# A change to a kernel

A Trainium2 kernel in raw Bass. Each change is traced through the code before it is run; then its result is given, and at the end why.

## The inputs

From the reference program:

~~~python
kernel_name = 'mk_seq_preln_d1_jaxref_r8_2a67a3'
~~~

The reference program's inputs, by name, type and shape:

~~~text
L0_attn_x: float32 [1, 2048, 128]
L0_attn_Wq: float32 [128, 128]
L0_attn_bq: float32 [128]
L0_attn_Wk: float32 [128, 128]
L0_attn_bk: float32 [128]
L0_attn_Wv: float32 [128, 128]
L0_attn_bv: float32 [128]
L0_attn_Wo: float32 [128, 128]
L0_attn_bo: float32 [128]
L0_attn_decay_params: float32 [16, 2]
L0_attn_mix_weights: float32 [16, 2]
L0_ffn_Wr: float32 [128, 8]
L0_ffn_br: float32 [8]
L0_ffn_W1: float32 [8, 128, 512]
L0_ffn_b1: float32 [8, 512]
L0_ffn_W2: float32 [8, 512, 128]
L0_ffn_b2: float32 [8, 128]
~~~

## The kernel

This version passes the check below. Parts that the changes do not touch are left out, as marked.

~~~python
from contextlib import ExitStack
import numpy as np
import concourse.bass as bass
from concourse import mybir
ALU = mybir.AluOpType
ACT = mybir.ActivationFunctionType
AX = mybir.AxisListType
F32 = mybir.dt.float32
BF16 = mybir.dt.bfloat16
F16 = mybir.dt.float16
F32R = mybir.dt.float32r
P = 128
S = 2048
E = 128
H, D, N = 16, 8, 2
T = S // P
QB = 512
NB = S // QB
BT = QB // P
X, F = 8, 512
FC = F // P
EPS = 1e-5
TOP_P = 0.8
WIDTHS = (1024, 512, 256, 128)
LV = len(WIDTHS)
V = LV + 1
ROWS = N * D
PAIRS = ((0, 0), (0, 1), (0, 2), (1, 0), (1, 1), (2, 0))
RUNS = ((0, 3), (3, 2), (5, 1))
KR = len(PAIRS) * ROWS
SH = KR + 3
ASLOTS, BSLOTS, PSLOTS = 3, 3, 6
U = 3
STEPS_IN_LOOP = 12
GROUP = 4
LAG = 3
EARLY = 1
AHEAD = 20
BUILD_ORDER = (V - 1,) + tuple(range(LV))
POOL_LINKS = 2 + N
UNITS = T * NB
BUILD_TICKS = (("base", (15,)), ("factor", (17, 21, 23, 25)), ("high", (27, 29, 31, 37, 39)),
               ("middle", (41, 43, 45, 47, 53)), ("powers", (59,)))
MAXIMA_SUMS = 2
def block_pieces(own, other, tile):
    if own != other:
        v = 0 if own // 2 != other // 2 else 1
        return [(v, 0, QB)]
    a = tile % BT
    return [(2, 256 * (1 - a // 2), 256), (3, 128 * (a ^ 1), 128), (V - 1, 128 * a, 128)]
def key_order(block):
    diag = [BT * block + a for a in range(BT)]
    rest = [j for j in range(T) if j // BT != block]
    out = []
    for a in range(BT):
        out += [diag[a]] + rest[3 * a:3 * a + 3]
    return out
def diagonals(n):
    return sum(key_order(u // T)[u % T] // BT == u // T for u in range(n))
def build_program(nc, a, out):
    ctx = ExitStack()
    with ctx:
        def sb(name, shape, dt=F32):
            return ctx.enter_context(nc.sbuf_tensor(name, shape, dt))
        def sem(name):
            return ctx.enter_context(nc.semaphore(name))
        xn = sb("xn", [P, T, E])
        ident = sb("ident", [P, P])
# ... lines 69 to 72 left out
        cols = sb("cols", [P, 8])
        wqk = sb("wqk", [P, H, 2 * ROWS])
# ... lines 75 to 81 left out
        mixt = sb("mixt", [P, H, 1 + N])
        mixh = sb("mixh", [P, 1 + N])
# ... lines 84 to 86 left out
        wst = sb("wst", [P, 2 * ROWS])
        masks = sb("masks", [P, U, P])
        maske = sb("maske", [P, 2, P])
        vals = sb("vals", [P, T, H, D])
        vh = sb("vh", [P, U, T, 32])
# ... lines 92 to 98 left out
        with ExitStack() as attention:
            def attn(name, shape, dt=F32):
                return attention.enter_context(nc.sbuf_tensor(name, shape, dt))
# ... lines 102 to 114 left out
        xL = sb("xL", [P, S], F32R)
# ... lines 116 to 118 left out
        xH = sb("xH", [P, S], F32R)
        SA = [ctx.enter_context(nc.psum_tensor(f"SA{i}", [P, QB], F32)) for i in range(ASLOTS)]
        SB = [ctx.enter_context(nc.psum_tensor(f"SB{i}", [P, QB], F32)) for i in range(BSLOTS)]
        PV = ctx.enter_context(nc.psum_tensor("PV", [P, QB], F32))
        MISC = ctx.enter_context(nc.psum_tensor("MISC", [P, QB], F32))
        in_x = [sem(f"in_x{i}") for i in range(NB)]
        in_c = sem("in_c")
# ... lines 126 to 128 left out
        ones_set = sem("ones_set")
# ... lines 130 to 132 left out
        normed = sem("normed")
        transposed = sem("transposed")
        xT_ready = sem("xT_ready")
        v_made = sem("v_made")
        v_ready = sem("v_ready")
        small = sem("small")
        small_act = sem("small_act")
        tables = sem("tables")
        wst_ready = sem("wst_ready")
        base_made = sem("base_made")
        base_ready = sem("base_ready")
        fac_ready = sem("fac_ready")
        maske_ready = sem("maske_ready")
        xs_ready = sem("xs_ready")
        high_ready = sem("high_ready")
        rest_ready = sem("rest_ready")
        middle_ready = sem("middle_ready")
        pool_chain = sem("pool_chain")
        parts_ready = sem("parts_ready")
        mask_ready = sem("mask_ready")
        staged = [sem(f"staged{s}") for s in range(U)]
        shifted = [sem(f"shifted{s}") for s in range(U)]
        a_made = sem("a_made")
        a_free = sem("a_free")
        a_masked = sem("a_masked")
        b_plain = sem("b_plain")
        b_raw = sem("b_raw")
# ... lines 160 to 162 left out
        pv_used = sem("pv_used")
# ... lines 164 to 171 left out
        x1_in, small_in, w1_in, w2_in = sem("x1_in"), sem("small_in"), sem("w1_in"), sem("w2_in")
        oT_made, oT_ready = sem("oT_made"), sem("oT_ready")
        wo_made, x1_ready = sem("wo_made"), sem("x1_ready")
        x1_biased = sem("x1_biased")
        lg_ready = sem("lg_ready")
        rt_made, rt_step, rt_act = sem("rt_made"), sem("rt_step"), sem("rt_act")
        gT_made, gT_ready = sem("gT_made"), sem("gT_ready")
        g_out = sem("g_out")
        g_in = [sem(f"g_in{i}") for i in range(NB * 2)]
        xL_ready = sem("xL_ready")
        w_rounded, w_split = sem("w_rounded"), sem("w_split")
        up_made = sem("up_made")
        up_out = sem("up_out")
        up_scaled = sem("up_scaled")
        h_high = sem("h_high")
        h_ready = sem("h_ready")
        h_free = sem("h_free")
        y_out, yT_made, y_done, stored = sem("y_out"), sem("yT_made"), sem("y_done"), sem("stored")
        n_consts = 8 * 16
        class Turn:
            def __init__(self, eng, index, value):
                self.eng, self.index, self.value = eng, index, value
        def count_turns(it, per_turn, n):
            if it is None:
                return n
            it.eng.reg_add(it.value, it.index * per_turn, n)
            return it.value
        def count(it, per_head, n):
            return count_turns(it, U * per_head, n)
        def apart(eng):
            eng.sem_inc(passed, 1)
        def head(it, k):
            return k if it is None else it.index * U + k
        def gathered(it, k):
            n = 16 * 2 * len(RUNS) * NB
            return count_turns(it, n, (k // U + 1) * n)
        def shifts(it, k):
            n = 16 * LV * NB
            return count_turns(it, n, (k // U + 1) * n)
        def turns(eng, body):
            value = eng.alloc_register("wait_value")
            with eng.Fori(0, STEPS_IN_LOOP // U) as index:
                body(Turn(eng, index, value), range(U))
            body(None, range(STEPS_IN_LOOP, H))
        def builds(it, k):
            return it is not None or k + U < H
# ... lines 218 to 243 left out
        def widen(ap, n):
            return ap.unsqueeze(2).broadcast_to([P, T, n])
# ... lines 246 to 248 left out
        FW = X * F
        x = f2[:, 0:T * E].rearrange("p (t e) -> p t e", e=E)
        x1 = vals[:].rearrange("p t h d -> p t (h d)")
# ... lines 252 to 259 left out
        wrv = f1[:, o1 + 32:o1 + 40]
# ... lines 261 to 263 left out
        lg = f1[:, o1 + 320:o1 + 448].rearrange("p (t x) -> p t x", x=X)
        gate = f1[:, o1 + 448:o1 + 576].rearrange("p (t x) -> p t x", x=X)
        rt1 = f1[:, o1 + 576:o1 + 592]
        rt2 = f1[:, o1 + 592:o1 + 608]
        cum = f1[:, o1 + 608:o1 + 736].rearrange("p (t x) -> p t x", x=X)
        eq0 = f1[:, o1 + 736:o1 + 864].rearrange("p (t x) -> p t x", x=X)
        oz = 2 * X * QB
        big1 = f0[:, oz:oz + T * X * X].rearrange("p (t a b) -> p t a b", a=X, b=X)
        big2 = f2[:, oz:oz + T * X * X].rearrange("p (t a b) -> p t a b", a=X, b=X)
        gateT = xn[:].rearrange("p t e -> p (t e)")
        free = parts[:].rearrange("p a v q -> p (a v q)").bitcast(F32)
        up = [free[:, 0:QB], free[:, QB:2 * QB], pvs[:, 0, :], pvs[:, 1, :]]
        hH, hL = ([hidden[:, part, i, :] for i in range(4)] for part in range(2))
        yT = probs[:, 2:2 + NB, :]
        block = ctx.enter_context(nc.Block())
        @block.sync
        def _(sp):
            for i in range(NB):
                sp.dma_start(x[:, BT * i:BT * (i + 1), :],
                             a["x"][QB * i:QB * (i + 1), :].rearrange("(t p) e -> p t e", p=P)).then_inc(in_x[i], 16)
            for dst, name in ((cols, "c_cols"), (dec, "dec"), (mixw, "mix"), (bqk, "bqk")):
                sp.dma_start(dst[:], a[name]).then_inc(in_t, 16)
            for dst, name in ((ident, "c_ident"), (wqk, "wqk"), (wv, "wv"), (bvo, "bvo"), (dist, "c_dist"),
                              (absd, "c_absd"), (groups, "c_groups"), (wo, "wo")):
                sp.dma_start(dst[:], a[name]).then_inc(in_c, 16)
            for s in range(U):
                sp.dma_start(stage[s][KR:P, 1], a["c_rest"]).then_inc(in_rest, 16)
            for s in range(U):
                if s == U - 1:
                    sp.wait_ge(normed, T)
                sp.dma_start(stage[s][SH:P, 0], a["c_rest"][SH - KR:]).then_inc(in_rest, 16)
            def gather(it, k):
                s = k % U
                sp.wait_ge(parts_ready, count(it, V, V * (k + 1)))
                for c, n in RUNS:
                    for side in range(2):
                        for i in range(NB):
                            p0 = 2 * ROWS * i + ROWS * side
                            src = parts[p0:p0 + ROWS, 0:n, :, :] if side else \
                                parts[p0:p0 + ROWS, PAIRS[c][0]:PAIRS[c][0] + 1, :, :].broadcast_to([ROWS, n, V, QB])
                            sp.dma_start(stage[s][ROWS * c:ROWS * (c + n), side, i, :, :],
                                         src).then_inc(staged[s], 16)
            def maxima_rows(it, k):
                s = k % U
                sp.wait_ge(nmT_ready, count(it, 1, k + 1))
                apart(sp)
                for i in range(NB):
                    for v in range(LV):
                        sp.dma_start(stage[s][KR:SH, 0, i, v, :], nmT[3 * BT * i:3 * BT * (i + 1), :])\
                            .then_inc(shifted[s], 16)
# ... lines 314 to 316 left out
            def turn(it, heads):
                for k in heads:
                    if it is not None or k + 1 < H:
                        maxima_rows(it, k + 1)
                    sp.wait_ge(exp_done, count(it, UNITS, UNITS * (k + 1) + BSLOTS))
                    apart(sp)
                    if builds(it, k):
                        gather(it, k + U)
                    if it is None and k == H - U:
                        sp.wait_ge(mask_ready, 2 * H)
                        sp.dma_start(x1, a["x"].rearrange("(t p) e -> p t e", p=P)).then_inc(x1_in, 16)
                        for dst, name, s in ((wrv, "wr", small_in), (brv, "br", small_in), (b1v, "b1", small_in),
                                             (b2v, "b2", small_in), (tiev, "c_tie", small_in), (w1, "w1", w1_in),
                                             (w2, "w2", w2_in)):
                            sp.dma_start(dst, a[name]).then_inc(s, 16)
            turns(sp, turn)
            sp.wait_ge(gT_ready, 4)
            sp.dma_start(a["scratch"], gateT[0:X, :]).then_inc(g_out, 16)
            sp.wait_ge(g_out, 16)
            for i in range(NB):
                if i >= 2:
                    sp.wait_ge(up_scaled, X * FC * (i - 1))
                for part, (e0, e1) in enumerate(((0, FIRST_GATES), (FIRST_GATES, X))):
                    sp.dma_start(gates[i][:, e0:e1, :], a["scratch"][e0:e1, QB * i:QB * (i + 1)].unsqueeze(0)
                                 .broadcast_to([P, e1 - e0, QB])).then_inc(g_in[2 * i + part], 16)
            for i in range(NB):
                sp.wait_ge(y_done, i + 1)
                sp.dma_start(out[QB * i:QB * (i + 1), :].rearrange("(t p) e -> p t e", p=P),
                             x1[:, BT * i:BT * (i + 1), :]).then_inc(stored, 16)
            sp.wait_ge(stored, 16 * NB)
        @block.gpsimd
        def _(pool):
            pool.memset(vh[:], 0.0).then_inc(ones_set, 1)
            pool.wait_ge(ones_set, 1)
            pool.memset(vh[:, :, :, D:D + 1], 1.0).then_inc(ones_set, 1)
            pool.sem_inc(o_ready, 1)
            pool.wait_ge(in_c, n_consts)
            pool.wait_ge(tables, 1)
            pool.wait_ge(v_ready, NB)
            def build(it, k):
                hd = head(it, k)
                done = [0]
                def link(ins):
                    done[0] += 1
                    ins.then_inc(pool_chain, 1)
                    pool.wait_ge(pool_chain, count(it, POOL_LINKS, POOL_LINKS * k + done[0]))
                if it is not None or k >= 1:
                    pool.wait_ge(base_made, count(it, 1, k))
                apart(pool)
                pool.tensor_copy(wst[:], wqk[:, bass.ds(hd, 1), :]).then_inc(wst_ready, 1)
                pool.wait_ge(base_ready, count(it, 1, k + 1))
                link(pool.tensor_copy(mixh[:], mixt[:, bass.ds(hd, 1), :]))
                if it is not None or k >= 1:
                    pool.wait_ge(parts_ready, count(it, V, V * k))
                apart(pool)
                pool.tensor_scalar(xs[:, V - 1, :], base[:], cols[:, 2:3], None, ALU.mult).then_inc(xs_ready, 1)
                link(pool.tensor_scalar(base[:], base[:], mixh[:, 0:1], None, ALU.mult))
                for v in range(LV):
                    pool.wait_ge(fac_ready, count(it, LV, LV * k + v + 1))
                    pool.tensor_tensor(xs[:, v, :], xs[:, v, :], base[:], ALU.mult).then_inc(xs_ready, 1)
                for n, v in enumerate(BUILD_ORDER):
                    pool.wait_ge(high_ready, count(it, V, V * k + n + 1))
                    pool.tensor_tensor(xs[:, v], xs[:, v], parts[:, 0, v], ALU.subtract).then_inc(rest_ready, 1)
                for n, v in enumerate(BUILD_ORDER):
                    pool.wait_ge(middle_ready, count(it, V, V * k + n + 1))
                    pool.tensor_tensor(parts[:, 2, v], xs[:, v], parts[:, 1, v], ALU.subtract)\
                        .then_inc(parts_ready, 1)
                pool.wait_ge(maske_ready, count(it, 1, k + 1))
                for n in range(N):
                    apart(pool)
                    link(pool.tensor_scalar(maske[:, n, :], maske[:, n, :], mixh[:, n + 1:n + 2], None, ALU.mult))
                if it is not None or k >= U:
                    pool.wait_ge(pv_used, count(it, UNITS, UNITS * (k - U + 1) + PSLOTS))
                pool.tensor_tensor(masks[:, k % U, :], maske[:, 0, :], maske[:, 1, :], ALU.add).then_inc(mask_ready, 1)
                pool.tensor_copy(vh[:, k % U, :, 0:D], x1[:, :, bass.ds(hd * D, D)]).then_inc(mask_ready, 1)
            for h in range(U):
                build(None, h)
            def output(it, k):
                hd = head(it, k)
                pool.wait_ge(rz_ready, count(it, 1, k + 1))
                pool.tensor_tensor(
                    xn[:, :, bass.ds(hd * D, D)], ou[:, :, 0:D],
                    widen(rz[:], D), ALU.mult).then_inc(o_ready, 1)
            def turn(it, heads):
                for k in heads:
                    if builds(it, k):
                        build(it, k + U)
                    output(it, k)
                    if it is None and k == H - 2:
                        pool.wait_ge(x1_in, 16)
                        pool.tensor_tensor(x1, x1, bvo[:, 1:2, :].broadcast_to([P, T, E]), ALU.add)\
                            .then_inc(x1_biased, 1)
            turns(pool, turn)
            for n, (whole, high, low) in enumerate(((w1, w1h, w1l), (w2, w2h, w2l))):
                pool.wait_ge(w_rounded, n + 1)
                pool.tensor_tensor(low, whole, high.bitcast(F32), ALU.subtract).then_inc(w_split, 1)
            for g in range(NB * X * FC):
                pool.wait_ge(h_high, g + 1)
                pool.tensor_tensor(hL[g % 4], up[g % 4], hH[g % 4].bitcast(F32), ALU.subtract).then_inc(h_ready, 1)
        @block.scalar
        def _(act):
# ... lines 418 to 423 left out
            act.wait_ge(bn_done, 2 * T)
            act.activation(rstd[:], mv[:, :, 1], ACT.Sqrt, bias=cols[:, 4:5]).then_inc(sqrt_done, 1)
            for g in range(NB):
                act.wait_ge(transposed, g + 1)
                act.activation(xT[:, QB * g:QB * (g + 1)], (MISC, PV)[g % 2][:, :], ACT.Copy).then_inc(xT_ready, 1)
            act.wait_ge(tables, 1)
            def build(it, k):
                hd = head(it, k)
                act.wait_ge(base_made, count(it, 1, k + 1))
                if it is not None or k >= 1:
                    act.wait_ge(xs_ready, count(it, V, V * k))
                act.activation(base[:], MISC[:, :], ACT.Identity, bias=bqk[:, bass.ds(hd, 1)],
                               scale=cols[:, 0:1]).then_inc(base_ready, 1)
            def factor(it, k, v):
                if v == 0 and (it is not None or k >= 1):
                    act.wait_ge(parts_ready, count(it, V, V * k))
                act.activation(xs[:, v, :], dist[:, QB * v:QB * (v + 1)], ACT.Exp,
                               scale=dec[:, bass.ds(head(it, k), 1)]).then_inc(fac_ready, 1)
            def high(it, k, v):
                act.wait_ge(xs_ready, count(it, V, V * k + v + 1))
                if v == 0 and (it is not None or k >= 1):
                    act.wait_ge(staged[(k - 1) % U], gathered(it, k - 1))
                act.activation(parts[:, 0, BUILD_ORDER[v], :], xs[:, BUILD_ORDER[v], :], ACT.Copy).then_inc(high_ready, 1)
            def middle(it, k, v):
                act.wait_ge(rest_ready, count(it, V, V * k + v + 1))
                act.activation(parts[:, 1, BUILD_ORDER[v], :], xs[:, BUILD_ORDER[v], :], ACT.Copy)\
                    .then_inc(middle_ready, 1)
            def powers(it, k):
                if it is not None or k >= 1:
                    act.wait_ge(mask_ready, count(it, 2, 2 * k))
                act.activation(maske[:, 0, :], absd[:], ACT.Exp, scale=dec[:, bass.ds(head(it, k) * 2 + H, 1)])
                act.activation(maske[:, 1, :], absd[:], ACT.Exp,
                               scale=dec[:, bass.ds(head(it, k) * 2 + (H + 1), 1)]).then_inc(maske_ready, 1)
            for h in range(U):
                build(None, h)
# ... lines 459 to 465 left out
            def turn(it, heads):
                units = [(k, n) for k in heads for n in range(UNITS)]
                for u in range(0, len(units), GROUP):
                    units[u], units[u + 1] = units[u + 1], units[u]
                for u, (k, n) in enumerate(units):
                    i, r = divmod(n, T)
                    if r % GROUP == 0:
                        act.wait_ge(b_diag, count(it, T, T * k + diagonals(n) + 1))
                    else:
                        act.wait_ge(b_plain, count(it, UNITS - T, (UNITS - T) * k + n - diagonals(n) + 1))
                    if r == LAG + 1 and u > T:
                        evacuate(it, *((k, i - 1) if i else (k - 1, NB - 1)))
                    act.wait_ge(pv_used, count(it, UNITS, k * UNITS + n + 1))
                    act.activation(probs[:, (k * UNITS + n) % PSLOTS, :], SB[(k * UNITS + n) % BSLOTS][:, :],
                                   ACT.Exp).then_inc(exp_done, 1)
                    if builds(it, k):
                        for task, when in BUILD_TICKS:
                            if n in when:
                                tasks = {"base": build, "factor": factor, "high": high, "middle": middle,
                                         "powers": powers}
                                which = (when.index(n),) if len(when) > 1 else ()
                                tasks[task](it, k + U, *which)
                evacuate(it, heads[-1], NB - 1)
            def evacuate(it, k, i):
                act.wait_ge(pv_used, count(it, UNITS, k * UNITS + T * (i + 1) + PSLOTS))
                act.wait_ge(pvs_free, count(it, NB, k * NB + i + 1))
                act.activation(pvs[:, i % 2, :], PV[:, :], ACT.Copy).then_inc(pv_out, 1)
            turns(act, turn)
            for g in range(NB):
                act.wait_ge(oT_made, g + 1)
                act.activation(xT[:, QB * g:QB * (g + 1)], SA[g % 2][:, :], ACT.Copy).then_inc(oT_ready, 1)
            act.wait_ge(w1_in, 16)
            act.activation(w1h, w1, ACT.Copy).then_inc(w_rounded, 1)
            act.wait_ge(bn_done, 4 * T)
            act.activation(rstd[:], mv[:, :, 1], ACT.Sqrt, bias=cols[:, 4:5]).then_inc(sqrt_done, 1)
            for g in range(NB):
                act.wait_ge(transposed, NB + g + 1)
                act.activation(xH[:, QB * g:QB * (g + 1)], SA[g % 2][:, :], ACT.Copy)\
                    .then_inc(xT_ready, 1)
            act.wait_ge(rt_step, 2)
            act.activation(lg[:], lg[:], ACT.Exp).then_inc(rt_act, 1)
            act.wait_ge(w2_in, 16)
            act.activation(w2h, w2, ACT.Copy).then_inc(w_rounded, 1)
            for g in range(NB):
                act.wait_ge(gT_made, g + 1)
                act.activation(gateT[0:X, QB * g:QB * (g + 1)], SB[g % 2][0:X, :], ACT.Copy).then_inc(gT_ready, 1)
            def high_part(g):
                act.wait_ge(up_scaled, g + 1)
                if g >= 4:
                    act.wait_ge(h_free, g - 3)
                act.activation(hH[g % 4], up[g % 4], ACT.Copy).then_inc(h_high, 1)
            def y_copy(i):
                act.wait_ge(h_free, X * FC * (i + 1))
                act.activation(yT[:, i, :], (PV, MISC)[i % 2][:, :], ACT.Copy).then_inc(y_out, 1)
            for g in range(NB * X * FC):
                i, u = divmod(g, X * FC)
                e, c = divmod(u, FC)
                act.wait_ge(up_made, g + 1)
                if g >= 4:
                    act.wait_ge(h_ready, g - 3)
                act.activation(up[g % 4], SA[g % 3][:, :], ACT.Relu, bias=b1v[:, e, c:c + 1]).then_inc(up_out, 1)
                if g >= 1:
                    high_part(g - 1)
# ... lines 529 to 533 left out
        def _(pe):
            pe.sem_inc(pv_used, PSLOTS)
            pe.sem_inc(pvs_free, 2)
            pe.wait_ge(in_c, n_consts)
            for g in range(NB):
                pe.wait_ge(normed, BT * (g + 1))
                if g >= 2:
                    pe.wait_ge(xT_ready, g - 1)
                for t in range(BT):
                    mm = pe.transpose((MISC, PV)[g % 2][:, P * t:P * (t + 1)], xn[:, BT * g + t, :], ident[:])
                mm.then_inc(transposed, 1)
            for g in range(NB):
                pe.wait_ge(xT_ready, g + 1)
                for t in range(BT):
                    c = BT * g + t
                    mm = pe.matmul((SA[0], SA[1], SA[2], SB[0])[g][:, P * t:P * (t + 1)], xT[:, P * c:P * (c + 1)],
                                   wv[:], start=True, stop=True, skip_group_check=True)
                mm.then_inc(v_made, 1)
            def base_product(it, k):
                pe.wait_ge(wst_ready, count(it, 1, k + 1))
                for i in range(NB):
                    mm = pe.matmul(MISC[32 * i:32 * (i + 1), :], wst[:], xT[:, QB * i:QB * (i + 1)],
                                   start=True, stop=True, skip_group_check=True)
                mm.then_inc(base_made, 1)
            pe.wait_ge(xT_ready, NB)
            base_product(None, 0)
            def rows(s, used, side, v, token, n):
                c0 = token % QB
                return stage[s][0:used, side, token // QB, v, c0:c0 + n]
            def a_unit(it, k, n):
                i, b = divmod(n, NB)
                s = k % U
                g = (k * UNITS + n)
                pe.wait_ge(a_free, count(it, UNITS, g + 1))
                bank = SA[g % ASLOTS]
                for v, c0, cn in block_pieces(i // BT, b, i):
                    mm = pe.matmul(bank[:, c0:c0 + cn], rows(s, KR, 0, v, P * i, P),
                                   rows(s, KR, 1, v, QB * b + c0, cn),
                                   start=True, stop=True, skip_group_check=True)
                mm.then_inc(a_made, 1)
            def maxima(it, k):
                pe.wait_ge(nm_step, count(it, 5, 5 * (k + 1)))
                apart(pe)
                pe.transpose(MISC[:, :].bitcast(BF16)[0:3 * T, 0:P], nmp[:].rearrange("p b a t -> p (b a t)"), identb[:])\
                  .then_inc(nmT_made, 1)
# ... lines 579 to 592 left out
            def turn(it, heads):
                for what, k, n in timeline(it, heads):
# ... lines 595 to 609 left out
                    elif what == "shift":
# ... lines 611 to 615 left out
                        pe.matmul(SB[(k * UNITS + n) % BSLOTS][:, c0:c0 + P], stage[s][KR:SH, 1, 0, 0, 0:P],
                                  stage[s][KR:SH, 0, i, 0, c0:c0 + P], start=False, stop=True,
                                  skip_group_check=True).then_inc(b_diag, 1)
                    elif what == "a":
                        m = n + AHEAD
# ... lines 621 to 630 left out
                    elif what == "pv":
                        i, r = divmod(GROUP * n, T)
                        if n == 0:
                            pe.wait_ge(mask_ready, count(it, 2, 2 * (k + 1)))
                        if r == 0:
                            pe.wait_ge(pv_out, count(it, NB, k * NB + i + 1))
                        pe.wait_ge(exp_done, count(it, UNITS, k * UNITS + GROUP * (n + 1) + BSLOTS))
                        for c in range(GROUP):
                            pe.matmul(PV[32 * c:32 * (c + 1), :], vh[:, s, key_order(i)[r + c], :],
                                      probs[:, (k * UNITS + GROUP * n + c) % PSLOTS, :],
                                      start=(r == 0), stop=(r == T - GROUP), skip_group_check=True)\
                                .then_inc(pv_used, 1)
                    elif what == "sum":
                        i, t = divmod(n, BT)
                        if t == 0:
                            pe.wait_ge(pv_out, count(it, NB, k * NB + i + 2))
                            pe.wait_ge(ou_step, count(it, NB, NB * k + i + 1))
                            if i == 0 and builds(it, k):
                                pe.wait_ge(base_ready, count(it, 1, k + U + 1))
                            if i == MAXIMA_SUMS and (it is not None or k + 1 < H):
                                pe.wait_ge(nmT_ready, count(it, 1, k + 2))
                        mm = pe.matmul(MISC[:, (D + 1) * t:(D + 1) * (t + 1)], pvs[:, i % 2, P * t:P * (t + 1)],
                                       groups[:], start=True, stop=True, skip_group_check=True)
                        if t == BT - 1:
                            mm.then_inc(pvs_free, 1)
            turns(pe, turn)
            pe.wait_ge(o_ready, H + 1)
            for g in range(NB):
                if g >= 2:
                    pe.wait_ge(oT_ready, g - 1)
                for t in range(BT):
                    mm = pe.transpose(SA[g % 2][:, P * t:P * (t + 1)], xn[:, BT * g + t, :], ident[:])
                mm.then_inc(oT_made, 1)
            for g in range(NB):
                pe.wait_ge(oT_ready, g + 1)
                if g >= 2:
                    pe.wait_ge(x1_ready, g - 1)
                for t in range(BT):
                    c = BT * g + t
                    mm = pe.matmul(SB[g % 2][:, P * t:P * (t + 1)], xT[:, P * c:P * (c + 1)], wo[:],
                                   start=True, stop=True, skip_group_check=True)
                mm.then_inc(wo_made, 1)
            for g in range(NB):
                pe.wait_ge(normed, T + BT * (g + 1))
                if g >= 2:
                    pe.wait_ge(xL_ready, g - 1)
                for t in range(BT):
                    mm = pe.transpose(SA[g % 2][:, P * t:P * (t + 1)], xn[:, BT * g + t, :], ident[:])
                mm.then_inc(transposed, 1)
            pe.wait_ge(xL_ready, NB)
            pe.wait_ge(small_in, 16 * 5)
            for t in range(T):
                for low, part in enumerate((xH, xL)):
                    mm = pe.matmul(SA[2][:, X * t:X * (t + 1)], part[:, P * t:P * (t + 1)].bitcast(F32), wrv,
                                   start=not low, stop=bool(low), skip_group_check=True)
            mm.then_inc(rt_made, 1)
            pe.wait_ge(rt_step, RT_STEPS)
            for g in range(NB):
                if g >= 2:
                    pe.wait_ge(gT_ready, g - 1)
                for t in range(BT):
                    mm = pe.transpose(SB[g % 2][0:X, P * t:P * (t + 1)], gate[:, BT * g + t, :], ident[:])
                mm.then_inc(gT_made, 1)
            total = NB * X * FC
            def split_product(bank, w_parts, x_parts, start, stop):
                for n, (w, x) in enumerate(((0, 0), (0, 1), (1, 0))):
                    mm = pe.matmul(bank[:, :], w_parts[w], x_parts[x],
                                   start=start and n == 0, stop=stop and n == 2, skip_group_check=True)
                return mm
            def up_product(g):
                i, u = divmod(g, X * FC)
                e, c = divmod(u, FC)
                if g == 0:
                    pe.wait_ge(w_split, 1)
                if g >= 3:
                    pe.wait_ge(up_out, g - 2)
                chunk, block = slice(P * c, P * (c + 1)), slice(QB * i, QB * (i + 1))
                split_product(SA[g % 3], (w1h[:, e, chunk], w1l[:, e, chunk]), (xH[:, block], xL[:, block]),
                              True, True).then_inc(up_made, 1)
            def down_product(g):
                i, u = divmod(g, X * FC)
                e, c = divmod(u, FC)
                bank = (PV, MISC)[i % 2]
                if g == 0:
                    pe.wait_ge(w_split, 2)
                if u == 0:
                    if i >= 2:
                        pe.wait_ge(y_out, i - 1)
                    pe.wait_ge(gT_ready, NB)
                    pe.matmul(bank[:, :], b2v, gateT[0:X, QB * i:QB * (i + 1)], start=True, stop=False,
                              skip_group_check=True)
                pe.wait_ge(h_ready, g + 1)
                split_product(bank, (w2h[:, e, c, :], w2l[:, e, c, :]), (hH[g % 4], hL[g % 4]),
                              False, u == X * FC - 1).then_inc(h_free, 1)
            def y_transposes(i):
                pe.wait_ge(y_out, i + 1)
                if i >= 2:
                    pe.wait_ge(y_done, i - 1)
                for t in range(BT):
                    mm = pe.transpose(SB[i % 2][:, P * t:P * (t + 1)], yT[:, i, P * t:P * (t + 1)], ident[:])
                mm.then_inc(yT_made, 1)
            for g in range(total + DOWN_LAG):
                if g < total:
                    up_product(g)
                if g >= DOWN_LAG:
                    down_product(g - DOWN_LAG)
                    if (g - DOWN_LAG) % (X * FC) == 5 and g > X * FC:
                        y_transposes((g - DOWN_LAG) // (X * FC) - 1)
            y_transposes(NB - 1)
        @block.vector
        def _(dve):
            dve.sem_inc(a_free, ASLOTS)
            dve.sem_inc(ou_step, 1)
            def step_of(s, count, ins):
                count[0] += 1
                ins.then_inc(s, 1)
                dve.wait_ge(s, count[0])
            for g in range(NB):
# ... lines 749 to 768 left out
            def statistics(src, g):
                for t in range(BT * g, BT * (g + 1)):
                    dve.bn_stats(stats[:, t, :], src[:, t, :]).then_inc(bn_done, 1)
            def normalise(src, part):
                dve.wait_ge(bn_done, 2 * T * part + T)
                for t in range(T):
                    dve.bn_aggr(mv[:, t, :], stats[:, t, :]).then_inc(bn_done, 1)
                dve.wait_ge(sqrt_done, part + 1)
                dve.reciprocal(rstd[:], rstd[:]).then_inc(rstd_ready, 1)
                dve.wait_ge(rstd_ready, part + 1)
                for t in range(T):
                    dve.tensor_scalar(xn[:, t, :], src[:, t, :], mv[:, t, 0:1], rstd[:, t:t + 1],
                                      ALU.subtract, ALU.mult).then_inc(normed, 1)
            normalise(x, 0)
            dve.wait_ge(in_c, n_consts)
            dve.tensor_copy(identb[:], ident[:])
            for g in range(NB):
                dve.wait_ge(v_made, g + 1)
                bank = (SA[0], SA[1], SA[2], SB[0])[g]
                for t in range(BT):
                    ins = dve.tensor_tensor(vals[:, BT * g + t, :, :].rearrange("p h d -> p (h d)"),
                                            bank[:, P * t:P * (t + 1)], bvo[:, 0, :], ALU.add)
                ins.then_inc(v_ready, 1)
            def a_max(it, k, n):
                i, b = divmod(n, NB)
                g = k * UNITS + n
                bank = SA[g % ASLOTS]
                dve.wait_ge(a_made, count(it, UNITS, g + 1))
                if b == i // BT:
                    if n == 0:
                        dve.wait_ge(mask_ready, count(it, 2, 2 * (k + 1)))
                    tile = bank[:, P * (i % BT):P * (i % BT + 1)]
                    dve.tensor_tensor(tile, tile, masks[:, k % U, :], ALU.mult).then_inc(a_masked, 1)
                    dve.wait_ge(a_masked, count(it, T, k * T + i + 1))
                dve.tensor_reduce(mx[:, n:n + 1], bank[:, :], AX.X, ALU.max).then_inc(a_free, 1)
            def finish(it, k):
                c = [0]
                def link(ins):
                    c[0] += 1
                    ins.then_inc(nm_step, 1)
                    dve.wait_ge(nm_step, count(it, 5, 5 * k + c[0]))
                dve.wait_ge(a_free, count(it, UNITS, (k + 1) * UNITS + ASLOTS))
# ... lines 811 to 817 left out
            def maxima_out(it, k):
                dve.wait_ge(nmT_made, count(it, 1, k + 1))
                if it is not None or k >= 1:
                    dve.wait_ge(shifted[(k - 1) % U], shifts(it, k - 1))
                dve.tensor_copy(nmT[:], MISC[:, :].bitcast(BF16)[0:3 * T, 0:P]).then_inc(nmT_ready, 1)
            def first_maxima():
                for n in range(UNITS):
                    a_max(None, 0, n)
                finish(None, 0)
                maxima_out(None, 0)
                for n in range(AHEAD):
                    a_max(None, 1, n)
            first_maxima()
            def mask(it, k, n):
                i, r = divmod(n, T)
                j = key_order(i)[r]
                if j // BT != i:
                    return
                c0 = P * (j % BT)
                tile = SB[(k * UNITS + n) % BSLOTS][:, c0:c0 + P]
                dve.wait_ge(b_raw, count(it, T, k * T + diagonals(n) + 1))
                dve.tensor_tensor(tile, tile, masks[:, k % U, :], ALU.mult).then_inc(b_masked, 1)
            def turn(it, heads):
                units = [(k, n) for k in heads for n in range(UNITS)]
                order = timeline(it, heads)
                for u in range(EARLY):
                    mask(it, *units[u])
                for what, k, n in order:
                    if what == "b":
                        u = (k - heads[0]) * UNITS + n + EARLY
                        if u < len(units):
                            mask(it, *units[u])
                    elif what == "a":
                        m = n + AHEAD
                        a_max(it, k + 1 + m // UNITS, m % UNITS)
                        if m == UNITS - 1:
                            finish(it, k + 1)
                    elif what == "maxima":
                        maxima_out(it, k + 1)
                    elif what == "sum" and n % BT == BT - 1:
                        i = n // BT
                        dve.wait_ge(pvs_free, count(it, NB, k * NB + i + 3))
                        if i == 0:
                            dve.wait_ge(o_ready, count(it, 1, k + 1))
                        dve.tensor_copy(ou[:, BT * i:BT * (i + 1), :],
                                        MISC[:, 0:BT * (D + 1)].rearrange("p (t d) -> p t d", t=BT))\
                            .then_inc(ou_step, 1)
                        if i == NB - 1:
                            dve.wait_ge(ou_step, count(it, NB, NB * (k + 1) + 1))
                            dve.reciprocal(rz[:], ou[:, :, D]).then_inc(rz_ready, 1)
# ... lines 868 to 871 left out
                rows = x1[:, BT * g:BT * (g + 1), :]
                dve.tensor_tensor(rows, rows, SB[g % 2][:, :].rearrange("p (t e) -> p t e", e=E), ALU.add)\
                   .then_inc(x1_ready, 1)
                dve.wait_ge(x1_ready, g + 1)
                statistics(x1, g)
            normalise(x1, 1)
            for g in range(NB):
                block = slice(QB * g, QB * (g + 1))
                dve.wait_ge(xT_ready, NB + g + 1)
                dve.tensor_tensor(xL[:, block], SA[g % 2][:, :], xH[:, block].bitcast(F32), ALU.subtract)\
                    .then_inc(xL_ready, 1)
            c = [0]
            def link(ins):
                step_of(rt_step, c, ins)
            dve.wait_ge(rt_made, 1)
            dve.wait_ge(small_in, 16 * 5)
            dve.tensor_tensor(lg[:], SA[2][:, 0:T * X].rearrange("p (t x) -> p t x", x=X),
                              brv.unsqueeze(1).broadcast_to([P, T, X]), ALU.add).then_inc(lg_ready, 1)
            dve.wait_ge(lg_ready, 1)
            link(dve.tensor_reduce(rt1, lg[:], AX.X, ALU.max))
            link(dve.tensor_tensor(lg[:], lg[:], widen(rt1, X), ALU.subtract))
            dve.wait_ge(rt_act, 1)
            link(dve.tensor_reduce(rt1, lg[:], AX.X, ALU.add))
            link(dve.reciprocal(rt2, rt1))
# ... lines 896 to 910 left out
            def add_y(i):
                dve.wait_ge(yT_made, i + 1)
                rows = x1[:, BT * i:BT * (i + 1), :]
                dve.tensor_tensor(rows, rows, SB[i % 2][:, :].rearrange("p (t e) -> p t e", e=E), ALU.add)\
                   .then_inc(y_done, 1)
# ... lines 916 to 928 left out
DOWN_LAG = 4
FIRST_GATES = 2
RT_STEPS = 16
def kernel(**inputs):
# ... lines 933 to 935 left out
    def everywhere(v):
        return np.broadcast_to(v, (P,) + v.shape)
    def qk_rows(q, k):
        q, k = (np.repeat(m.reshape(H, 1, D, -1), N, 1) for m in (q, k))
        return np.stack([q, k], 1).reshape(H, 2 * ROWS, -1)
    wqk = qk_rows(g["attn_Wq"], g["attn_Wk"]).transpose(2, 0, 1)
    bqk = np.tile(qk_rows(g["attn_bq"], g["attn_bk"])[:, :, 0].T, (NB, 1))
    dec = g["attn_decay_params"]
    by_row = np.tile(np.repeat(dec.T, D, 0), (2 * NB, 1))
# ... lines 945 to 948 left out
    cols = np.zeros((P, 8), np.float32)
# ... lines 950 to 956 left out
    arrays = {
# ... lines 958 to 969 left out
        "c_groups": np.tile(np.eye(2 * ROWS, D + 1, dtype=np.float32), (NB, 1)),
# ... lines 971 to 978 left out
    for name, v in arrays.items():
        feed[f"in_{name}"] = np.ascontiguousarray(v)
        aps[name] = nc.dram_tensor(f"in_{name}", v.shape, mybir.dt.from_np(v.dtype), kind="ExternalInput").ap()
    aps["scratch"] = nc.dram_tensor("scratch", (X, S), F32, kind="Internal").ap()
    out = nc.dram_tensor("out", (S, E), F32, kind="ExternalOutput").ap()
# ... lines 984 to 987 left out
~~~

## The check

Each version is built for the chip and then run in the instruction-level simulator with its race detector on. The run must end, and the outputs must be finite and agree with the reference within bounds. A version can fail by a data race, a semaphore race, a deadlock, NaN or inf, wrong values, a read of memory that it has not written, or a refusal by the build. The simulator fills memory that was never written with NaN and refuses most reads of bytes that still belong to an earlier tile.

## Change 1, to the kernel above

~~~diff
--- before.py
+++ after.py
@@ -147,7 +147,7 @@
         high_ready = sem("high_ready")
         rest_ready = sem("rest_ready")
         middle_ready = sem("middle_ready")
-        pool_chain = sem("pool_chain")
+        build_chain = sem("build_chain")
         parts_ready = sem("parts_ready")
         mask_ready = sem("mask_ready")
         staged = [sem(f"staged{s}") for s in range(U)]
@@ -178,6 +178,7 @@
         gT_made, gT_ready = sem("gT_made"), sem("gT_ready")
         g_out = sem("g_out")
         g_in = [sem(f"g_in{i}") for i in range(NB * 2)]
+        x2T_ready = sem("x2T_ready")
         xL_ready = sem("xL_ready")
         w_rounded, w_split = sem("w_rounded"), sem("w_split")
         up_made = sem("up_made")
@@ -270,11 +271,48 @@
         oz = 2 * X * QB
         big1 = f0[:, oz:oz + T * X * X].rearrange("p (t a b) -> p t a b", a=X, b=X)
         big2 = f2[:, oz:oz + T * X * X].rearrange("p (t a b) -> p t a b", a=X, b=X)
+        x2T = xn[:].rearrange("p t e -> p (t e)")
         gateT = xn[:].rearrange("p t e -> p (t e)")
         free = parts[:].rearrange("p a v q -> p (a v q)").bitcast(F32)
         up = [free[:, 0:QB], free[:, QB:2 * QB], pvs[:, 0, :], pvs[:, 1, :]]
         hH, hL = ([hidden[:, part, i, :] for i in range(4)] for part in range(2))
         yT = probs[:, 2:2 + NB, :]
+        def build_vectors(eng, it, k):
+            hd = head(it, k)
+            done = [0]
+            def link(ins):
+                done[0] += 1
+                ins.then_inc(build_chain, 1)
+                eng.wait_ge(build_chain, count(it, POOL_LINKS, POOL_LINKS * k + done[0]))
+            if it is not None or k >= 1:
+                eng.wait_ge(base_made, count(it, 1, k))
+            apart(eng)
+            eng.tensor_copy(wst[:], wqk[:, bass.ds(hd, 1), :]).then_inc(wst_ready, 1)
+            eng.wait_ge(base_ready, count(it, 1, k + 1))
+            link(eng.tensor_copy(mixh[:], mixt[:, bass.ds(hd, 1), :]))
+            if it is not None or k >= 1:
+                eng.wait_ge(parts_ready, count(it, V, V * k))
+            apart(eng)
+            eng.tensor_scalar(xs[:, V - 1, :], base[:], cols[:, 2:3], None, ALU.mult).then_inc(xs_ready, 1)
+            link(eng.tensor_scalar(base[:], base[:], mixh[:, 0:1], None, ALU.mult))
+            for v in range(LV):
+                eng.wait_ge(fac_ready, count(it, LV, LV * k + v + 1))
+                eng.tensor_tensor(xs[:, v, :], xs[:, v, :], base[:], ALU.mult).then_inc(xs_ready, 1)
+            for n, v in enumerate(BUILD_ORDER):
+                eng.wait_ge(high_ready, count(it, V, V * k + n + 1))
+                eng.tensor_tensor(xs[:, v], xs[:, v], parts[:, 0, v], ALU.subtract).then_inc(rest_ready, 1)
+            for n, v in enumerate(BUILD_ORDER):
+                eng.wait_ge(middle_ready, count(it, V, V * k + n + 1))
+                eng.tensor_tensor(parts[:, 2, v], xs[:, v], parts[:, 1, v], ALU.subtract)\
+                    .then_inc(parts_ready, 1)
+            eng.wait_ge(maske_ready, count(it, 1, k + 1))
+            for n in range(N):
+                apart(eng)
+                link(eng.tensor_scalar(maske[:, n, :], maske[:, n, :], mixh[:, n + 1:n + 2], None, ALU.mult))
+            if it is not None or k >= U:
+                eng.wait_ge(pv_used, count(it, UNITS, UNITS * (k - U + 1) + PSLOTS))
+            eng.tensor_tensor(masks[:, k % U, :], maske[:, 0, :], maske[:, 1, :], ALU.add).then_inc(mask_ready, 1)
+            eng.tensor_copy(vh[:, k % U, :, 0:D], x1[:, :, bass.ds(hd * D, D)]).then_inc(mask_ready, 1)
         block = ctx.enter_context(nc.Block())
         @block.sync
         def _(sp):
@@ -350,47 +388,9 @@
             pool.wait_ge(ones_set, 1)
             pool.memset(vh[:, :, :, D:D + 1], 1.0).then_inc(ones_set, 1)
             pool.sem_inc(o_ready, 1)
-            pool.wait_ge(in_c, n_consts)
-            pool.wait_ge(tables, 1)
-            pool.wait_ge(v_ready, NB)
-            def build(it, k):
-                hd = head(it, k)
-                done = [0]
-                def link(ins):
-                    done[0] += 1
-                    ins.then_inc(pool_chain, 1)
-                    pool.wait_ge(pool_chain, count(it, POOL_LINKS, POOL_LINKS * k + done[0]))
-                if it is not None or k >= 1:
-                    pool.wait_ge(base_made, count(it, 1, k))
-                apart(pool)
-                pool.tensor_copy(wst[:], wqk[:, bass.ds(hd, 1), :]).then_inc(wst_ready, 1)
-                pool.wait_ge(base_ready, count(it, 1, k + 1))
-                link(pool.tensor_copy(mixh[:], mixt[:, bass.ds(hd, 1), :]))
-                if it is not None or k >= 1:
-                    pool.wait_ge(parts_ready, count(it, V, V * k))
-                apart(pool)
-                pool.tensor_scalar(xs[:, V - 1, :], base[:], cols[:, 2:3], None, ALU.mult).then_inc(xs_ready, 1)
-                link(pool.tensor_scalar(base[:], base[:], mixh[:, 0:1], None, ALU.mult))
-                for v in range(LV):
-                    pool.wait_ge(fac_ready, count(it, LV, LV * k + v + 1))
-                    pool.tensor_tensor(xs[:, v, :], xs[:, v, :], base[:], ALU.mult).then_inc(xs_ready, 1)
-                for n, v in enumerate(BUILD_ORDER):
-                    pool.wait_ge(high_ready, count(it, V, V * k + n + 1))
-                    pool.tensor_tensor(xs[:, v], xs[:, v], parts[:, 0, v], ALU.subtract).then_inc(rest_ready, 1)
-                for n, v in enumerate(BUILD_ORDER):
-                    pool.wait_ge(middle_ready, count(it, V, V * k + n + 1))
-                    pool.tensor_tensor(parts[:, 2, v], xs[:, v], parts[:, 1, v], ALU.subtract)\
-                        .then_inc(parts_ready, 1)
-                pool.wait_ge(maske_ready, count(it, 1, k + 1))
-                for n in range(N):
-                    apart(pool)
-                    link(pool.tensor_scalar(maske[:, n, :], maske[:, n, :], mixh[:, n + 1:n + 2], None, ALU.mult))
-                if it is not None or k >= U:
-                    pool.wait_ge(pv_used, count(it, UNITS, UNITS * (k - U + 1) + PSLOTS))
-                pool.tensor_tensor(masks[:, k % U, :], maske[:, 0, :], maske[:, 1, :], ALU.add).then_inc(mask_ready, 1)
-                pool.tensor_copy(vh[:, k % U, :, 0:D], x1[:, :, bass.ds(hd * D, D)]).then_inc(mask_ready, 1)
-            for h in range(U):
-                build(None, h)
+            pool.wait_ge(mask_ready, 2)
+            for h in range(1, U):
+                build_vectors(pool, None, h)
             def output(it, k):
                 hd = head(it, k)
                 pool.wait_ge(rz_ready, count(it, 1, k + 1))
@@ -400,7 +400,7 @@
             def turn(it, heads):
                 for k in heads:
                     if builds(it, k):
-                        build(it, k + U)
+                        build_vectors(pool, it, k + U)
                     output(it, k)
                     if it is None and k == H - 2:
                         pool.wait_ge(x1_in, 16)
@@ -500,8 +500,8 @@
             act.activation(rstd[:], mv[:, :, 1], ACT.Sqrt, bias=cols[:, 4:5]).then_inc(sqrt_done, 1)
             for g in range(NB):
                 act.wait_ge(transposed, NB + g + 1)
-                act.activation(xH[:, QB * g:QB * (g + 1)], SA[g % 2][:, :], ACT.Copy)\
-                    .then_inc(xT_ready, 1)
+                act.activation(xH[:, QB * g:QB * (g + 1)], SA[g % 2][:, :], ACT.Copy).then_inc(xT_ready, 1)
+                act.activation(x2T[:, QB * g:QB * (g + 1)], SA[g % 2][:, :], ACT.Copy).then_inc(x2T_ready, 1)
             act.wait_ge(rt_step, 2)
             act.activation(lg[:], lg[:], ACT.Exp).then_inc(rt_act, 1)
             act.wait_ge(w2_in, 16)
@@ -670,28 +670,12 @@
                     mm = pe.matmul(SB[g % 2][:, P * t:P * (t + 1)], xT[:, P * c:P * (c + 1)], wo[:],
                                    start=True, stop=True, skip_group_check=True)
                 mm.then_inc(wo_made, 1)
-            for g in range(NB):
-                pe.wait_ge(normed, T + BT * (g + 1))
-                if g >= 2:
-                    pe.wait_ge(xL_ready, g - 1)
-                for t in range(BT):
-                    mm = pe.transpose(SA[g % 2][:, P * t:P * (t + 1)], xn[:, BT * g + t, :], ident[:])
-                mm.then_inc(transposed, 1)
-            pe.wait_ge(xL_ready, NB)
-            pe.wait_ge(small_in, 16 * 5)
-            for t in range(T):
-                for low, part in enumerate((xH, xL)):
-                    mm = pe.matmul(SA[2][:, X * t:X * (t + 1)], part[:, P * t:P * (t + 1)].bitcast(F32), wrv,
-                                   start=not low, stop=bool(low), skip_group_check=True)
-            mm.then_inc(rt_made, 1)
-            pe.wait_ge(rt_step, RT_STEPS)
-            for g in range(NB):
-                if g >= 2:
-                    pe.wait_ge(gT_ready, g - 1)
-                for t in range(BT):
-                    mm = pe.transpose(SB[g % 2][0:X, P * t:P * (t + 1)], gate[:, BT * g + t, :], ident[:])
-                mm.then_inc(gT_made, 1)
-            total = NB * X * FC
+            def router_product(g):
+                pe.wait_ge(x2T_ready, g + 1)
+                pe.wait_ge(small_in, 16 * 5)
+                for t in range(BT * g, BT * (g + 1)):
+                    pe.matmul(SA[2][:, X * t:X * (t + 1)], x2T[:, P * t:P * (t + 1)], wrv,
+                              start=True, stop=True, skip_group_check=True).then_inc(rt_made, 1)
             def split_product(bank, w_parts, x_parts, start, stop):
                 for n, (w, x) in enumerate(((0, 0), (0, 1), (1, 0))):
                     mm = pe.matmul(bank[:, :], w_parts[w], x_parts[x],
@@ -707,6 +691,28 @@
                 chunk, block = slice(P * c, P * (c + 1)), slice(QB * i, QB * (i + 1))
                 split_product(SA[g % 3], (w1h[:, e, chunk], w1l[:, e, chunk]), (xH[:, block], xL[:, block]),
                               True, True).then_inc(up_made, 1)
+            for g in range(NB):
+                pe.wait_ge(normed, T + BT * (g + 1))
+                if g >= 2:
+                    pe.wait_ge(xL_ready, g - 1)
+                    pe.wait_ge(x2T_ready, g - 1)
+                for t in range(BT):
+                    mm = pe.transpose(SA[g % 2][:, P * t:P * (t + 1)], xn[:, BT * g + t, :], ident[:])
+                mm.then_inc(transposed, 1)
+                if g >= 1:
+                    router_product(g - 1)
+            router_product(NB - 1)
+            pe.wait_ge(xL_ready, NB)
+            up_product(0)
+            up_product(1)
+            pe.wait_ge(rt_step, RT_STEPS)
+            for g in range(NB):
+                if g >= 2:
+                    pe.wait_ge(gT_ready, g - 1)
+                for t in range(BT):
+                    mm = pe.transpose(SB[g % 2][0:X, P * t:P * (t + 1)], gate[:, BT * g + t, :], ident[:])
+                mm.then_inc(gT_made, 1)
+            total = NB * X * FC
             def down_product(g):
                 i, u = divmod(g, X * FC)
                 e, c = divmod(u, FC)
@@ -730,7 +736,7 @@
                     mm = pe.transpose(SB[i % 2][:, P * t:P * (t + 1)], yT[:, i, P * t:P * (t + 1)], ident[:])
                 mm.then_inc(yT_made, 1)
             for g in range(total + DOWN_LAG):
-                if g < total:
+                if 2 <= g < total:
                     up_product(g)
                 if g >= DOWN_LAG:
                     down_product(g - DOWN_LAG)
@@ -789,6 +795,9 @@
                     ins = dve.tensor_tensor(vals[:, BT * g + t, :, :].rearrange("p h d -> p (h d)"),
                                             bank[:, P * t:P * (t + 1)], bvo[:, 0, :], ALU.add)
                 ins.then_inc(v_ready, 1)
+            dve.wait_ge(v_ready, NB)
+            dve.wait_ge(ones_set, 2)
+            build_vectors(dve, None, 0)
             def a_max(it, k, n):
                 i, b = divmod(n, NB)
                 g = k * UNITS + n
@@ -883,7 +892,7 @@
             c = [0]
             def link(ins):
                 step_of(rt_step, c, ins)
-            dve.wait_ge(rt_made, 1)
+            dve.wait_ge(rt_made, T)
             dve.wait_ge(small_in, 16 * 5)
             dve.tensor_tensor(lg[:], SA[2][:, 0:T * X].rearrange("p (t x) -> p t x", x=X),
                               brv.unsqueeze(1).broadcast_to([P, T, X]), ALU.add).then_inc(lg_ready, 1)
~~~

### Trace

1. Hunks in order:
 - `pool_chain` is renamed `build_chain`.
 - New semaphore `x2T_ready`.
 - New name `x2T`, over the bytes of `xn` (as `gateT` is), and shared `build_vectors(eng, it, k)`.
 - Pool loses its waits on `in_c`, `tables`, `v_ready` and its own `build`. It waits `mask_ready` 2 and builds heads 1 and 2.
 - ACT adds a copy SA[g%2] to `x2T`.
 - PE gets `router_product` per group into SA[2]. `up_product(0)` and `(1)` come before the gate transposes, and the main loop starts ups at 2.
 - DVE waits `v_ready`, `ones_set`, builds head 0, and later waits `rt_made` T=16.

2. Who covers the waits removed from Pool? Pool's first build follows `pool.wait_ge(mask_ready, 2)`. Only DVE's head 0 can supply the first two increments, since Pool's own come later. DVE has passed `in_c`, `v_ready` NB and `ones_set` 2 by then. `tables` arrives through ACT: `act.wait_ge(tables, 1)` precedes ACT's `base_ready` increment, which DVE waits for. All three removed waits are therefore inherited.

3. Does DVE itself see `mixt` and `cols` in time? Before `base_ready` 1 it touches only `wqk` (in_c) and `wst`. The reads of `mixt` and `cols[:, 2:3]` come after `eng.wait_ge(base_ready, ...)`, hence after `tables`. Some producer lines (749 to 768) are left out, but where DVE is the producer its own `step_of` waits order them.

4. Head 0 run on DVE, k=0:
 - `wst_ready` 1, then PE base product, `base_made` 1, ACT `base_ready` 1.
 - Links give `build_chain` 1 (mixh) and 2 (base scaled). `xs_ready` is 1 for xs[4], then 2..5 after `fac_ready` 1..4.
 - ACT `high` n waits `xs_ready` n+1. BUILD_ORDER is 4,0,1,2,3, the write order, so each subtract after `high_ready` n+1 sees completed xs.
 - `rest_ready`, then `middle_ready`, then `parts_ready` 1..5.
 - maske links take `build_chain` to 3 and 4, and POOL_LINKS is 4.
 
 The VectorE page warns that consecutive DVE instructions do not make a read-after-write safe. Each such pair here has a wait: base and mixh by links, xs through ACT, maske by links, vals by `v_ready` NB.

5. Is DVE's early blocking a cycle? PE's v matmuls precede `wst_ready`, and DVE drains them before building. ACT's head-0 tasks formerly completed with Pool in order before head 1, so they do not need head 1. `first_maxima` needs `mask_ready` 2 anyway. PE and ACT lines 459-465 and 579-592 are left out, but DVE now performs precisely the work its own first mask wait required.

6. Semaphores with two incrementing engines. Head 1 on Pool waits `base_made` 1, `base_ready` 2, `parts_ready` 5, `build_chain` 5. All DVE increments to `build_chain`, `xs_ready` and `parts_ready` precede its second `mask_ready` increment, and Pool's follow it. A middle trip (k+U in the loop) uses Pool's own register through `count(it, ...)`. The last build, head 15, reaches `build_chain` 64, and no target moved. `passed` gains DVE increments from `apart`; no printed line waits on it.

7. vh: DVE writes vh[:,0,:,0:8] after `ones_set` 2, so both memsets have landed. Pool's slots 1 and 2 follow `mask_ready` 2, so they too follow the zeroing. Operands of the DVE build are all SBUF and start at partition 0.

8. x2T over xn: could ACT overwrite rows still needed? Group g covers columns 512g..512g+511, which are tiles 4g..4g+3. `act.wait_ge(transposed, NB + g + 1)` means PE read those four tiles, and PE waited `normed` for them. Groups g+1.. lie elsewhere. gateT later overwrites rows 0:8 only after `gT_made`. That follows `rt_step` 16, which follows `rt_made` 16, the last read of x2T.

9. Router: `x2T_ready` g+1 and `small_in` 80 guard the reads. Output [128,8] goes to SA[2] columns 8t..8t+7, each with start and stop, and no group accumulates across instructions, so first_mm's bank-wide bit clear loses nothing. Sixteen increments meet `dve.wait_ge(rt_made, T)`. Both operands are plain F32, and the product uses the unsplit transposed value, the quantity formerly summed from xH and xL.

10. SA[0] and SA[1] reuse: transposes at g=2 wait `xL_ready` 1 and `x2T_ready` 1; at g=3 both wait 2. `up_product(0)` follows `xL_ready` 4 and router_product(3)'s `x2T_ready` 4, so every reader of both banks is done. `up_product(2)` into SA[2] follows `rt_step` 16, after DVE read the logits. Up products 0 and 1 need `w_split` 1, which depends on ACT's w1h copy and Pool, not on the router, so no cycle forms. `2 <= g < total` keeps 128 `up_made` increments.

11. The new second read of SA[g%2]: ACT's first copy raises `xT_ready`. DVE's xL subtract waits only for that, while ACT goes straight to the x2T copy of the same bank. Does anything order those two? Nothing printed does. Both only read, so bytes and results do not depend on order, and no write precedes both completions (step 10). Yet the Trainium skill's PSUM page says ScalarE read with VectorE read on one bank and quadrant raises a collision on the chip. This stays open: it fails only if the detector counts read against read.

12. Weighing: the build move, aliases, counts and bank reuse close by named lines. The remaining exposure is the unordered pair of reads in step 11, which would be met as a bank conflict if the check covers reads. As a conflict of bytes it does not exist, because neither side writes. The riskiest new write, x2T over xn, is closed by `act.wait_ge(transposed, NB + g + 1)`. The forecast leans to a pass, with the bank conflict as the first alternative.

Verdict before the run: it passes the check (chance of passing: 60 in 100).

### Result

The version failed with a data race.

~~~text
PsumBankConflict: PSUM bank conflict (core 0): DVE READ(SA0) and the earlier Activation READ(SA0) both use PSUM bank 0, partitions 0-31, and nothing orders them: the earlier instruction is Activation instruction #1375 and engine DVE is only synchronized with Activation instructions through #1374.
Prior Instruction I-3410 : ACT Activation out=[dt.float32@xn_set:[[2048, 128], [1, 512]]] in=[dt.float32@SA0_set:[[512, 128], [1, 512]], 0, 1, 0] func=ActivationFunctionType.Copy  update:S[x2T_ready]++1
Current Instruction I-11406 : DVE TensorTensor wait:S[xT_ready]>=5 out=[dt.float32r@xL_set:[[2048, 128], [1, 512]]] in=[dt.float32@SA0_set:[[512, 128], [1, 512]], dt.float32@xH_set:[[2048, 128], [1, 512]]] op=AluOpType.subtract  update:S[xL_ready]++1
~~~

## Trying a fix

Step 11 found this fault. At g = 0 DVE waits only for `xT_ready` 5, which covers Activation #1374; #1375, the `x2T` copy, still reads SA0. The repair must hold DVE's `xL` subtract until `x2T_ready` g + 1; that line serves all four groups.

~~~diff
--- before.py
+++ after.py
@@ -888,4 +888,5 @@
                 block = slice(QB * g, QB * (g + 1))
                 dve.wait_ge(xT_ready, NB + g + 1)
+                dve.wait_ge(x2T_ready, g + 1)
                 dve.tensor_tensor(xL[:, block], SA[g % 2][:, :], xH[:, block].bitcast(F32), ALU.subtract)\
                     .then_inc(xL_ready, 1)
~~~

Each `xL` subtract now follows both ACT copies of its bank, and ACT's next read of that bank follows `xL_ready` through PE's transposes (g = 0 and 1) or its first two up products (g = 2 and 3). ACT needs only `transposed` for these copies, so the added wait closes no cycle, and no count changes. The remaining risk is a fault later in the tail, at the early up products or the `gateT` writes over `x2T`, which the first stop could hide; both look ordered by printed waits. Chance of passing: 88 in 100.

The patched version passed the check.

The pass confirms that the `x2T_ready` wait removes the read conflict and that no later fault was hidden; the patched version was not run on a chip. It cures the fault and keeps the whole change. It gives up only the overlap of DVE's subtract with ACT's second copy on one bank, which was the fault itself. Putting the `x2T` copy before the `xH` copy is another place to mend, not tried here.

## Why change 1 failed

Two engines' reads of one PSUM bank and quadrant need an order between them even though neither writes. The rule comes from the message and from the PSUM page, which agree: that page measured ScalarE-read with VectorE-read raising `PSUM_COLLISION` with wrong data. Before the change ACT's only read of each group's transposes was the one that raised `xT_ready`, so DVE's read followed it. This kernel on a chip: not run.

The trace in hindsight. Step 11 found the pair, then left it open, because "it fails only if the detector counts read against read", and step 12 leaned to a pass since "neither side writes". What went unweighed was the page that step 11 cited, which counts reads against reads as collisions. A bank conflict is about the bank, not the bytes, so "bytes and results do not depend on order" does not hold for a chip: colliding reads there mostly return wrong data. The printed code and that page sufficed to forecast the failure.

Step 10's byte ordering holds, and the patched version passed with it unchanged. Step 6's "no printed line waits on" `passed` is accurate. Step 9's claim that the router operand is "the quantity formerly summed from xH and xL" is right.

To carry over. When a change adds a second read of a PSUM bank on one engine, check that every other engine's read of that bank in the same quadrant is ordered against that read too, not only against the first. Two unordered reads by ScalarE and VectorE of one bank and quadrant are already a conflict.
